# A change to a kernel

A Trainium2 kernel in raw Bass. Each change is traced through the code before it is run; then its result is given, and at the end why.

## The kernel

This version passes the check below. Parts that the changes do not touch are left out, as marked.

~~~python
from contextlib import ExitStack
import concourse.bass as bass
from concourse import mybir
ALU = mybir.AluOpType
ACT = mybir.ActivationFunctionType
F32 = mybir.dt.float32
I32 = mybir.dt.int32
BF16 = mybir.dt.bfloat16
AX = mybir.AxisListType.X
P = 128
D = 256
EPS = 1e-5
ALPHA = 0.1
LAYERS = 5
GRP = 4
RING = 16
SCOL = 8
LOG_P = 7
FAR = 2.0 ** 96
def build(nc, x, src, dst, etype, norm, w_rel, w_comp, w_loop, h_bias, w_qkv, w_mix0, b_mix0,
# ... lines 21 to 23 left out
    NT = -(-N // P)
# ... lines 25 to 28 left out
    R = w_comp.shape[0]
    NB = w_comp.shape[1]
    HID = w_f1.shape[1]
    HB = HID // P
    NX = w_e1.shape[0]
# ... lines 34 to 38 left out
    J1 = -(-E1 // P)
    J2 = -(-E2 // P)
    T1 = -(-2 * ((E1 + NT * (2 * P - 1)) // (2 * P)) // RING) * RING
    T2 = -(-2 * ((E2 + NT * (2 * P - 1)) // (2 * P)) // RING) * RING
# ... lines 43 to 46 left out
    bins1 = dram("bins1", (P * T1 + P * J1, W1R), I32)
    bins2 = dram("bins2", (P * T2 + P * J2, W2R), I32)
    hr = dram("hr", (NP, R * D))
    feat = dram("feat", (NP, D))
    rows20 = dram("rows20", (NP, C20))
    hr_rows = hr.rearrange("n (r o) -> (n r) o", r=R)
    with ExitStack() as ctx:
# ... lines 54 to 57 left out
        TW = NT * D
        big = sb("big", [P, 3 * TW])
        r_agg, r_xt, r_x = big[:, 0:TW], big[:, TW:2 * TW], big[:, 2 * TW:3 * TW]
        agg = r_agg.rearrange("p (t n) -> p t n", t=NT)
        xt = r_xt.rearrange("p (t h n) -> p t h n", t=NT, h=2)
        y0 = r_xt.rearrange("p (t n) -> p t n", t=NT)
        xs = r_x.rearrange("p (t n) -> p t n", t=NT)
        ring = sb("ring", [P, RING, D])
        sel = sb("sel", [P, RING, P])
        tab1 = sb("tab1", [P, T1 + RING, W1R], I32)
        pay2 = sb("pay2", [P, J2 * (W2R + 1)], I32)
        tab2x = pay2[:, 0:(T2 + RING) * W2R].rearrange("p (t w) -> p t w", w=W2R)
        tab2 = pay2[:, 0:T2 * W2R].rearrange("p (t w) -> p t w", w=W2R)
        hit1 = sb("hit1", [1, T1 // 2], I32)
        hit2 = sb("hit2", [1, T2 // 2], I32)
        ringf = ring[:, :, :].rearrange("p s n -> p (s n)")
        tabf = tab1[:, :, :].rearrange("p t w -> p (t w)").bitcast(F32)
        idx = sb("idx", [P, RING, 1], I32)
        idx2 = idx[:, :, 0]
        scat = sb("scat", [P, 2, SCOL, 4], I32)
        iota_r = sb("iota_r", [P, P])
        ident = sb("ident", [P, P])
        ones = sb("ones", [P, P])
        before = sb("before", [P, P])
# ... lines 82 to 89 left out
        sm_i = sb("sm_i", [P, 2, 64], I32)
# ... lines 91 to 96 left out
        pb = [ctx.enter_context(nc.psum_tensor(f"pb{i}", [P, 512], F32)) for i in range(8)]
        def cut(region, at, shape, dt=F32):
            n = 1
            for s in shape:
                n *= s
            v = region[:, at:at + (n if dt is not BF16 else n // 2)]
            if dt is not F32:
                v = v.bitcast(dt)
            if len(shape) == 2:
                v = v.rearrange("p (a b) -> p a b", a=shape[0])
# ... lines 107 to 118 stand in the diff
        FILL = T1 // 8
        fill1 = cut(r_agg, 4 * R * D + J1 * (W1R + 1), [FILL * W1R], I32)
# ... lines 121 to 128 stand in the diff
        x_t1, x_t2 = cut(ringf, 2560, [D]), cut(ringf, 2816, [D])
        m_max = cut(ringf, 3072, [16])
        f_w1, f_w2 = cut(r_agg, 0, [2, HID]), cut(r_agg, 2 * HID, [HB, D])
# ... lines 132 to 135 left out
        f_key = cut(r_agg, 8 * HID + 1600, [16], I32)
# ... lines 137 to 146 left out
        a_g = cut(r_ax, 0, [T2, C20])
        a_selT = cut(r_ax, T2 * C20, [RING, P])
        a_far = cut(r_ax, T2 * C20 + RING * P, [4 * P], BF16)
        a_nsel = sel[:, :, :].rearrange("p s n -> p (s n)").bitcast(BF16)[:, 0:RING * P].rearrange(
            "p (s n) -> p s n", s=RING)
        a_sel = (sel, cut(tabf, 0, [RING, P]))
        a_lo = [cut(ringf, 3500 + RING * b, [RING]) for b in range(2)]
        a_g20 = cut(ringf, 0, [RING, C20])
        a_rows = cut(ringf, 320, [NT, C20])
        a_row = cut(ringf, 1300, [5, 16])
        a_wg = cut(ringf, 1380, [2, 16])
        a_am = cut(ringf, 1412, [NT, 8])
        a_mx = cut(ringf, 1804, [NT, 4])
        a_sum = cut(ringf, 2000, [NT, C20])
        a_msg = cut(ringf, 2980, [RING, C20])
        a_z, a_ee, a_z2 = (cut(ringf, 3300 + 64 * i, [RING, 4]) for i in range(3))
        e_w1, e_w2 = cut(r_agg, 0, [NX, 2 * XH]), cut(r_agg, 4096, [NX, XB * D])
        e_ht = cut(r_agg, 8192, [2, XB, 512])
        e_b1 = cut(r_agg, 12288, [NX * XB])
        gates = cut(tabf, 0, [NT, NX])
        e_b2 = tabf[0:1, 256:256 + NX * D].rearrange("p (e n) -> p e n", e=NX)
# ... lines 168 to 171 left out
        def S(name):
            if name not in names:
                names[name] = sem(name)
            return names[name]
        def tiles(eng, body):
            body(0, 0, 0, True, False)
            body(1, 0, 1, True, False)
            with eng.Fori(1, NT // 2, 1) as pair:
                body(pair * 2, pair * 2, 0, False, False)
                body(pair * 2 + 1, pair * 2, 1, False, False)
            body(NT - 1, NT - 1, 0, False, True)
        def col(v):
            return bass.ds(v, 1)
        def node(a, t):
            return a[:, t, :] if isinstance(t, int) else a[:, col(t), :].rearrange("p a n -> p (a n)")
        def bc(a, shape):
            return a.broadcast_to(shape)
        def one(a, t):
            return a[:, t:t + 1] if isinstance(t, int) else a[:, col(t)]
# ... lines 191 to 193 left out
        GRAPHS = {
# ... lines 195 to 197 left out
        def ln_vector(dve, k, extra=None, store_sem=None):
            v = nc.vector
            with dve.Fori(0, NT, 1) as t:
                v.bn_stats(st[:, col(t), :].rearrange("p a n -> p (a n)"), node(xs, t))
# ... lines 202 to 216 left out
            def body(t, te, slot, first, last):
                if not first:
                    dve.wait_ge(S("ln_turned"), t + (k * NT - 1))
                    if store_sem is not None:
                        dve.wait_ge(store_sem[slot], 8 * te)
                v.tensor_scalar(xn[:, slot, :], node(xs, t), one(mean, t), one(rstd, t),
# ... lines 223 to 226 left out
            tiles(dve, body)
# ... lines 228 to 245 left out
        def ln_tensor(pe, k):
            def body(t, te, slot, first, last):
# ... lines 248 to 254 left out
            tiles(pe, body)
        def ln_scalar(act, k):
            root_scalar(act, "ln", sm[:, 2, 0:NT], sm[:, 0, 0:NT], k + 1)
            def body(t, te, slot, first, last):
                act.wait_ge(S("ln_turned"), t + (k * NT + 1))
                nc.scalar.copy(xtile(t), pb[slot][:, 0:D]).then_inc(S("ln_xt"), 1)
            tiles(act, body)
        def bin_vector(dve, k):
            v = nc.vector
# ... lines 264 to 283 stand in the diff
            counts, off, tot = sm[:, 0, :], sm[:, 1, :], sm[:, 2, :]
            ntile, incl, base = sm[:, 3, 0:NT], sm[:, 4, 0:NT], sm[:, 5, 0:NT]
            v.memset(counts, 0.0)
            dve.drain()
            with dve.Fori(0, NT, 1) as h:
                v.tensor_scalar(mask, hi, iota_r[:, col(h)], None, ALU.is_equal)
                dve.drain()
                v.tensor_reduce(counts[:, col(h)], mask, AX, ALU.add)
# ... lines 292 to 294 left out
            v.tensor_scalar(sm_i[:, 0, 0:NT], pb[1][:, 0:NT], float(2 * P - 1), None, ALU.add)
            dve.drain()
            v.tensor_scalar(sm_i[:, 1, 0:NT], sm_i[:, 0, 0:NT], LOG_P + 1, None, ALU.logical_shift_right)
# ... lines 298 to 300 left out
            v.tensor_tensor_scan(incl, ones[:, 0:NT], ntile, 0.0, ALU.mult, ALU.add)
            dve.drain()
            v.tensor_tensor(base, incl, ntile, ALU.subtract)
            dve.drain()
            v.tensor_copy(sm[:, 11, 0:NT], base)
            v.scalar_tensor_tensor(out=off[:, 0:NT], in0=base, scalar=float(2 * P), in1=pb[0][:, 0:NT],
                                   op0=ALU.mult, op1=ALU.add)
            v.drain().then_inc(S("base"), 1)
            with dve.Fori(0, NT, 1) as h:
                v.tensor_scalar(mask, hi, iota_r[:, col(h)], None, ALU.is_equal)
                dve.drain()
                v.tensor_tensor_scan(scan, on, mask, off[:, col(h)], ALU.mult, ALU.add)
                dve.drain()
                v.tensor_tensor(scan, scan, mask, ALU.mult)
# ... lines 315 to 329 stand in the diff
            v.tensor_tensor(rank, rank, mask, ALU.mult)
            dve.drain()
            v.tensor_tensor(pay[:, :, 0], scan, rank, ALU.add)
# ... lines 333 to 336 left out
            v.tensor_scalar(it_ge[0:NT, 0:T // 2], it_row[0:NT, 0:T // 2], sm[0:NT, 6, 0:1], None, ALU.is_ge)
            v.drain().then_inc(S("atleast"), 1)
            dve.wait_ge(S("hits"), k)
            for i, c in enumerate(range(0, T // 2, 512)):
                w = min(512, T // 2 - c)
                v.tensor_scalar(q["hit"][0:1, c:c + w], pb[3 + i][0:1, 0:w], -1.0, None, ALU.add)
            v.drain().then_inc(S(f"hit{k}"), 1)
        def bin_tensor(pe, k):
            T = GRAPHS[k]["T"]
            pe.wait_ge(S("counts"), k)
            nc.tensor.matmul(pb[0][:, 0:64], before[:, :], sm[:, 0, :], start=True, stop=True)
            nc.tensor.matmul(pb[1][:, 0:64], ones[:, :], sm[:, 0, :], start=True,
                             stop=True).then_inc(S("offsets"), 1)
            pe.wait_ge(S("base"), k)
            nc.tensor.transpose(pb[2][0:NT, 0:P], sm[:, 11, 0:NT], ident[:, :]).then_inc(S("baseT"), 1)
            pe.wait_ge(S("atleast"), k)
            for i, c in enumerate(range(0, T // 2, 512)):
                w = min(512, T // 2 - c)
                mm = nc.tensor.matmul(pb[3 + i][0:1, 0:w], ones[0:NT, 0:1], it_ge[0:NT, c:c + w],
                                      start=True, stop=True)
            mm.then_inc(S("hits"), 1)
        def scatter_plan(k):
            n = GRAPHS[k]["J"]
            return n, n // (2 * SCOL), n % (2 * SCOL)
        def scatter_pool(pool, k):
            q = GRAPHS[k]
            W = q["W"]
            pay = q["pay"].rearrange("p (j w) -> p j w", w=W + 1)
# ... lines 365 to 367 left out
            def body(it, g, cnt, first):
                if not first:
                    pool.wait_ge(S(f"scat{k}_{g}"), it * (16 * SCOL))
                at = it * (2 * SCOL) + g * SCOL
                nc.gpsimd.tensor_copy(scat[:, g, 0:cnt, 0:W + 1], pay[:, bass.ds(at, cnt), :])
# ... lines 373 to 391 left out
        NIT1, NIT2 = T1 // RING, T2 // RING
        NG = RING // GRP
        def gather_pool(pool, ph, nit, table, dst_of, layer=None):
            def body(it):
                for g in range(NG):
                    pool.wait_ge(S(ph + "_idx"), it * NG + (g + 1))
                    pool.nop(nofuse=True)
# ... lines 399 to 404 left out
        def stage_idx(act, ph, tab, it, g, need):
            act.wait_ge(S(ph + "_used"), need)
            at = it * RING + g * GRP
            nc.scalar.copy(idx2[:, g * GRP:g * GRP + GRP],
                           tab[:, bass.ds(at, GRP), 0]).then_inc(S(ph + "_idx"), 1)
        def build_sel(dve, ph, tab, word, it):
            for g in range(NG):
                for c in range(GRP):
                    s = g * GRP + c
                    lo = tab[:, bass.ds(it * RING + s, 1), word].bitcast(F32)
                    ins = nc.vector.tensor_scalar(sel[:, s, :], iota_r[:, :], lo, None, ALU.is_equal)
                ins.then_inc(S(ph + "_sel"), 1)
        block = ctx.enter_context(nc.Block())
        @block.sync
        def _(sp):
# ... lines 420 to 425 stand in the diff
            sp.wait_ge(S("fills"), 1)
            for i in range(8):
                for k, f, FL in ((1, fill1, FILL), (2, fill2, FILL2)):
                    q = GRAPHS[k]
                    rows = q["bins"][0:P * q["T"], :].rearrange("(p t) w -> p (t w)", p=P)
                    n = FL * q["W"]
                    sp.dma_start(rows[:, i * n:(i + 1) * n], f).then_inc(S(f"filled{k}"), 16)
            for i in range(NB):
                sp.dma_start(w_base[:, i, :].rearrange("p (h o) -> p h o", h=2),
                             w_rel[i].rearrange("(h p) o -> p h o", p=P)).then_inc(S("w_rel"), 16)
            sp.dma_start(sm[:, 10, 0:R * NB], w_comp.rearrange("r b -> (r b)").partition_broadcast(P)).then_inc(S("w_rel"), 16)
# ... lines 437 to 455 stand in the diff
            sp.dma_start(m_out, w_mix0).then_inc(S("w_mix0"), 16)
            sp.wait_ge(S("x1"), 1)
# ... lines 458 to 470 left out
            def put_feat0(t, te, slot, first, last):
                sp.wait_ge(S("ln_normed"), t + (2 * NT + 1))
                sp.dma_start(feat[bass.ds(t * P, P), :], xn[:, slot, :]).then_inc(S(f"f0_put{slot}"), 16)
            tiles(sp, put_feat0)
            scattered(sp, 2)
            sp.dma_start(tab2, bins2[0:P * T2, :].rearrange("(p t) w -> p t w", p=P)).then_inc(S("tab2"), 16)
            with sp.Fori(0, LAYERS, 1) as layer:
                with sp.Fori(0, NT // 7, 1) as c:
                    sp.wait_ge(S("gc_out"), layer * NT + c * 7 + 7)
                    sp.dma_start(feat[bass.ds(c * (7 * P), 7 * P), :].rearrange("(t p) d -> p t d", p=P),
                                 agg[:, bass.ds(c * 7, 7), :]).then_inc(S("gc_put"), 16)
# ... lines 482 to 490 left out
            for e in range(NX):
# ... lines 492 to 498 left out
            sp.dma_start(out[(NT - 1) * P:N, :], xs[0:LAST, NT - 1, :]).then_inc(S("out"), 16)
            sp.wait_ge(S("out"), 32)
# ... lines 501 to 510 stand in the diff
                g.memset(f, 0)
# ... lines 512 to 518 stand in the diff
            g.iota(k_spare[2], [[1, J2]], base=P * T2, channel_multiplier=J2)
            g.memset(ident[:, :], 0.0)
            g.memset(xs[:, NT - 1, :], 0.0)
            g.memset(tab1[:, T1:T1 + RING, :], 0)
            g.memset(ones[:, :], 1.0)
# ... lines 524 to 529 left out
            g.tensor_copy(iota_r[:, :], ii)
            g.tensor_copy(it_row, it_ge.bitcast(I32))
            g.affine_select(out=ident[:, :], in_=ident[:, :], compare_op=ALU.not_equal, fill=1.0, base=0,
                            pattern=[[1, P]], channel_multiplier=-1)
            g.affine_select(out=before[:, :], in_=before[:, :], compare_op=ALU.is_gt, fill=0.0, base=0,
                            pattern=[[1, P]], channel_multiplier=-1)
            g.affine_select(out=valid[:, :], in_=valid[:, :], compare_op=ALU.is_ge, fill=0.0, base=N - 1,
                            pattern=[[-P, NT]], channel_multiplier=-1)
            for m, w in ((mask32, 32), (mask64, 64)):
                v = m[:, :].rearrange("p (g c) -> p g c", c=w)
                g.affine_select(out=v, in_=v, compare_op=ALU.is_ge, fill=0.0, base=0,
                                pattern=[[-w, P // w], [0, w]], channel_multiplier=1)
                pool.drain()
                g.affine_select(out=v, in_=v, compare_op=ALU.is_ge, fill=0.0, base=w - 1,
# ... lines 544 to 561 left out
            with pool.Fori(0, NIT2 // 2, 1) as q:
                for b in range(2):
                    n = q * 2 + b
                    pool.wait_ge(S("gb_mm"), n + 1)
                    pool.nop(nofuse=True)
# ... lines 567 to 572 left out
        def stage_pass(act, ph, evac=None, mms=1, start=None):
# ... lines 574 to 578 left out
            def body(t, te, slot, first, last):
                if not last:
                    if not (isinstance(t, int) and t == 0):
                        act.wait_ge(S(ph + "_mm"), t * mms)
                    stage(t + 1, 1 - slot)
                if evac is not None:
                    evac(t, te, slot, first, last)
            tiles(act, body)
        @block.scalar
        def _(act):
            a = nc.scalar
# ... lines 590 to 596 stand in the diff
                    a.copy(hstage[:, slot, c * 512:c * 512 + 512], pb[4 + c][:, :]).then_inc(S("hr_act"), 1)
            stage_pass(act, "hr", hr_evac, mms=4)
            act.wait_ge(S("tab1"), 16)
# ... lines 600 to 612 left out
            def m0_evac(t, te, slot, first, last):
# ... lines 614 to 625 left out
            act.sem_inc(S("fh_act"), 4)
# ... lines 627 to 643 left out
            with act.Fori(0, LAYERS, 1) as layer:
                act.wait_ge(S("gc_tab"), layer + 1)
# ... lines 646 to 650 left out
                                       tab1[:, bass.ds(it * RING + g * GRP, GRP), 0]).then_inc(S("gc_idx"), 1)
                act.wait_ge(S("gc_summed"), layer + 1)
# ... lines 653 to 665 stand in the diff
            stage_pass(act, "gt")
            act.wait_ge(S("tab2"), 16)
# ... lines 668 to 673 left out
            with act.Fori(0, NIT2, 1) as it:
                for g in range(NG):
# ... lines 676 to 681 left out
                    act.nop(nofuse=True)
                    a.copy(a_g[:, bass.ds(it * RING + g * GRP, GRP), :], a_g20[:, g * GRP:g * GRP + GRP, :])
                    if g:
                        act.wait_ge(S("ga_dmm"), it * RING + g * GRP)
                        act.nop(nofuse=True)
                        ga_idx(it + 1, g - 1)
                act.wait_ge(S("ga_dmm"), it * RING + RING)
                act.nop(nofuse=True)
# ... lines 690 to 709 left out
            act.wait_ge(S("w_moe"), 16 * (3 * NX + 1))
            act.sem_inc(S("eh_act"), 4)
            def xgelu(c, width):
                for e in range(NX):
                    for b in range(XB):
                        n = e * XB + b
                        act.wait_ge(S("eh_mm"), c * (NX * XB) + n + 1)
# ... lines 717 to 721 left out
        def mm2(out_, slot, rhs, n, last=True, start=True):
            for h in range(2):
                m = nc.tensor.matmul(out_, xn[:, slot, h * P:h * P + P], rhs(h), start=(h == 0 and start),
                                     stop=(h == 1 and last))
            return m
        @block.tensor
        def _(pe):
# ... lines 729 to 735 stand in the diff
                pe.wait_ge(S("st"), t + (0 * NT + 1))
# ... lines 737 to 746 stand in the diff
                    pe.wait_ge(S("rg_sel"), it * NG + (g + 1))
                    pe.wait_ge(S("rg_scaled"), it * NG + (g + 1))
                    pe.wait_ge(S("rg_added"), it * NG + (g + 1))
                    for c in range(GRP):
                        s = g * GRP + c
                        k, h = s // 2 % 4, c % 2
                        te_.matmul(pb[k][:, 0:D], sel[:, s, :], ring[:, s, :], start=(h == 0), stop=(h == 1))
                        m = te_.matmul(pb[4 + k][:, 0:1], sel[:, s, :], ones[:, 0:1], start=(h == 0), stop=(h == 1))
# ... lines 755 to 773 left out
                               start=(h == 0), stop=(h == 1))
            m.then_inc(S("kt_mm"), 1)
# ... lines 776 to 787 stand in the diff
                r = LAST if last else P
# ... lines 789 to 794 stand in the diff
                m = te_.transpose(pb[0][:, h * P:h * P + P], m_qkv[:, h, 0:P], ident[:, :])
            pe.wait_ge(S("m0_ctx"), 1)
# ... lines 797 to 802 left out
            def x1_body(t, te, slot, first, last):
# ... lines 804 to 806 left out
                for i, w in enumerate((wl, wm)):
                    mm2(pb[2 * i + slot][:, 0:D], slot, lambda h: w[:, h, :], D, last=False)
                    m = te_.matmul(pb[2 * i + slot][:, 0:D], ones[0:1, :], brow[0:1, i, :], start=False, stop=True)
                m.then_inc(S("x1_mm"), 1)
            tiles(pe, x1_body)
            ln_tensor(pe, 1)
            pe.wait_ge(S("w_ffn"), 16 * 6)
            with pe.Fori(0, 32, 1) as i:
                pe.wait_ge(S("th_cnt"), i + 1)
                te_.matmul(pb[7][:, 0:1], ones[:, :], f_cnt[:, 0:1], start=True, stop=True).then_inc(S("th_mm"), 1)
            pe.wait_ge(S("th_eq"), 1)
            te_.matmul(pb[4][:, 0:NT], ones[:, :], f_gt[:, 0:NT], start=True, stop=True)
            te_.matmul(pb[5][:, 0:NT], before[:, :], f_eq[:, 0:NT], start=True, stop=True)
            te_.matmul(pb[6][:, 0:NT], ones[:, :], f_eq[:, 0:NT], start=True, stop=True).then_inc(S("th_pre"), 1)
            pe.wait_ge(S("coef"), 1)
            pe.wait_ge(S("ln_xt"), 2 * NT)
            def ffn(c, n):
# ... lines 824 to 833 left out
                for j in range(n):
# ... lines 835 to 838 left out
                    te_.matmul(pb[4 + j][:, 0:D], ones[0:1, :], brow[0:1, 0, :], start=False,
# ... lines 840 to 847 left out
            for i, w in enumerate(g_w[0:3]):
                for ih in range(2):
                    for oh in range(2):
                        at = (0, D, 0)[i] + oh * P
                        m = te_.transpose(pb[(0, 0, 2)[i] + ih][:, at:at + P],
# ... lines 853 to 855 left out
            def kv1(t, te, slot, first, last):
                pe.wait_ge(S("st"), t + (3 * NT + 1))
                if not first:
# ... lines 859 to 869 stand in the diff
                r = LAST if last else P
                for h in range(2):
                    m = te_.matmul(pb[2 + slot][:, h * P:h * P + P], g_kv[0:r, slot, D + h * P:D + h * P + P],
# ... lines 873 to 878 stand in the diff
                m = te_.matmul(pb[4 + h][:, 0:D], g_acc[:, h, :], g_wo[:, h, :], start=True, stop=True)
            m.then_inc(S("g_am"), 1)
# ... lines 881 to 887 left out
            def y0_body(t, te, slot, first, last):
# ... lines 889 to 891 left out
                mm2(pb[slot][:, 0:D], slot, lambda h: wm[:, h, :], D, last=False)
                te_.matmul(pb[slot][:, 0:D], ones[0:1, :], brow[0:1, 0, :], start=False, stop=True)
                mm2(pb[2 + slot][:, 0:D], slot, lambda h: wl[:, h, :], D).then_inc(S("y0_mm"), 1)
            tiles(pe, y0_body)
            pe.sem_inc(S("gc_used"), NG)
            pe.sem_inc(S("gc_mm"), 1)
            with pe.Fori(0, LAYERS, 1) as layer:
                with pe.Fori(0, NIT1, 1) as it:
                    for g in range(NG):
# ... lines 901 to 904 left out
                        for pair in (2 * g, 2 * g + 1):
                            for h in range(2):
                                for s in (2 * pair, 2 * pair + 1):
                                    m = te_.matmul(pb[pair % 4][:, h * P:h * P + P], ring[:, s, h * P:h * P + P],
                                                   sel[:, s, :], start=(s % 2 == 0), stop=(s % 2 == 1))
                        m.then_inc(S("gc_used"), 1)
                def fin(t, te, slot, first, last):
                    pe.wait_ge(S("gc_st"), layer * NT + t + 1)
                    pe.wait_ge(S("gc_fin"), layer * NT + t + 1)
                    mm2(pb[4 + slot][:, 0:D], slot, lambda h: wl[:, h, :], D).then_inc(S("gc_mm"), 1)
                tiles(pe, fin)
# ... lines 916 to 918 left out
            def gt(t, te, slot, first, last):
# ... lines 920 to 923 left out
            tiles(pe, gt)
            pe.wait_ge(S("rows"), 1)
            pe.sem_inc(S("ga_red"), 8)
            with pe.Fori(0, NIT2, 1) as it:
                for s in range(RING):
# ... lines 929 to 934 left out
                    for h in range(HEADS):
                        m = te_.matmul(pb[s % 8][:, h * P:h * P + P], bc(a_g20[:, s, 16 + h:17 + h], [P, P]),
# ... lines 937 to 946 left out
            def node_values(n, hits):
                for s in range(RING):
                    if s % GRP == 0:
                        pe.wait_ge(S("gb_selT"), n * NG + (s // GRP + 1))
                    m = te_.matmul(pb[2][:, s * 8:s * 8 + 8], a_selT[:, s, :], node(a_am, hits[s // 2]), start=True, stop=True)
                m.then_inc(S("gb_eg"), 1)
            def pe_hits(n):
                return nc.values_load_multi_w_load_instructions(
                    hit2[0:1, bass.ds(n * (RING // 2), RING // 2)], engines=(mybir.EngineType.PE,),
# ... lines 956 to 968 left out
            pe.sem_inc(S("gb_mm"), 2)
# ... lines 970 to 978 left out
            pe.wait_ge(S("w_moe"), 16 * (3 * NX + 1))
            pe.wait_ge(S("ln_xt"), 5 * NT)
            def moe(c, n):
                def hidden(e):
                    for b in range(XB):
                        pe.wait_ge(S("eh_act"), c * (NX * XB) + e * XB + b + 1)
# ... lines 985 to 992 left out
                def output(e):
                    pe.wait_ge(S("eh_act"), c * (NX * XB) + (e + 1) * XB + 4)
                    for j in range(n):
                        pe.wait_ge(S("eo_dve"), c * (4 * NX) + e * n + j + 1 + (4 - n))
# ... lines 997 to 999 left out
                        te_.matmul(pb[4 + j][:, 0:D], ones[0:1, :], e_b2[0:1, e, :], start=False,
                                   stop=True).then_inc(S("eo_mm"), 1)
                for e in range(NX):
# ... lines 1003 to 1005 left out
                output(NX - 1)
# ... lines 1007 to 1010 left out
        def _(dve):
            v = nc.vector
# ... lines 1013 to 1020 stand in the diff
                for r in range(R):
                    c = sm[:, 10, r * NB + b:r * NB + b + 1]
                    base = w_base[:, b, :].rearrange("p (h o) -> p h o", h=2)
                    if b == 0:
                        v.tensor_scalar(w4[:, :, r, :], base, c, None, ALU.mult)
                    else:
                        v.scalar_tensor_tensor(out=w4[:, :, r, :], in0=base, scalar=c, in1=w4[:, :, r, :],
                                               op0=ALU.mult, op1=ALU.add)
                dve.drain()
# ... lines 1030 to 1042 stand in the diff
            dve.wait_ge(S("filled1"), 16 * 8)
            dve.wait_ge(S("filled2"), 16 * 8)
            v.memset(r_agg, 0.0)
# ... lines 1046 to 1048 left out
            dve.sem_inc(S("rg_added"), 2)
# ... lines 1050 to 1053 left out
            with dve.Fori(0, NIT1, 1) as it:
                hits = hits_of(hit1, it)
                build_sel(dve, "rg", tab1, 1, it)
                for g in range(NG):
                    dve.wait_ge(S("rg_used"), it * NG + (g + 1 + NG))
                    for pair in (2 * g, 2 * g + 1):
                        o, dg = node(agg, hits[pair]), one(deg, hits[pair])
# ... lines 1061 to 1065 left out
            def red(c, slot):
                dve.wait_ge(S("kt_mm"), c + 1)
                v.tensor_reduce(m_max[:, col(c)] if not isinstance(c, int) else m_max[:, c:c + 1],
# ... lines 1069 to 1082 left out
            def m0_add(t, te, slot, first, last):
# ... lines 1084 to 1086 left out
            tiles(dve, m0_add)
# ... lines 1088 to 1098 left out
            def x1(t, te, slot, first, last):
                dve.wait_ge(S("x1_mm"), t + 1)
                v.tensor_tensor(x_t1, node(agg, t), pb[slot][:, 0:D], ALU.add)
                v.tensor_tensor(x_t2, node(xs, t), pb[2 + slot][:, 0:D], ALU.add)
                v.drain().then_inc(S("x1_dve"), 1)
                v.scalar_tensor_tensor(out=node(xs, t), in0=x_t1, scalar=0.0, in1=x_t2, op0=ALU.max, op1=ALU.add)
# ... lines 1105 to 1181 left out
            dve.sem_inc(S("fo_dve"), 4)
            def ffn_out(c, n):
                for j in range(n):
                    t = c * 4 + j
                    dve.wait_ge(S("fo_mm"), t + 1)
                    v.scalar_tensor_tensor(out=node(xs, t), in0=pb[4 + j][:, 0:D], scalar=one(coef, t), in1=node(xs, t),
# ... lines 1188 to 1202 left out
            def kv_stats(t, te, slot, first, last):
                dve.wait_ge(S("k1_mm"), t + 1)
                for i in range(8):
                    o = g_st[:, t * 8 + i, :] if isinstance(t, int) else node(g_st, t * 8 + i)
                    ins = v.bn_stats(o, pb[slot][:, i * 64:i * 64 + 64])
                ins.then_inc(S("k1_dve"), 1)
            tiles(dve, kv_stats)
# ... lines 1210 to 1221 left out
            def kv_norm(t, te, slot, first, last):
# ... lines 1223 to 1229 left out
                v.tensor_tensor(o, pb[slot][:, :].rearrange("p (g n) -> p g n", g=8), bc(m, sh), ALU.subtract)
                dve.drain()
                v.tensor_tensor(o, o, bc(r, sh), ALU.mult)
                dve.drain()
# ... lines 1234 to 1244 stand in the diff
            v.drain().then_inc(S("g_ctx"), 1)
            dve.wait_ge(S("g_am"), 1)
            for h in range(2):
# ... lines 1248 to 1253 left out
            def y0_part(t, te, slot, first, last):
                dve.wait_ge(S("y0_mm"), t + 1)
                v.tensor_tensor(node(xs, t), node(xs, t), pb[slot][:, 0:D], ALU.add)
                v.tensor_scalar(node(y0, t), pb[2 + slot][:, 0:D], ALPHA, None, ALU.mult)
                v.drain().then_inc(S("y0_dve"), 1)
            tiles(dve, y0_part)
            v.memset(r_agg, 0.0)
            v.drain().then_inc(S("gc_tab"), 1)
            dve.sem_inc(S("gc_added"), 2)
            dve.sem_inc(S("gc_fin"), 2)
            with dve.Fori(0, LAYERS, 1) as layer:
                with dve.Fori(0, NIT1, 1) as it:
                    n = layer * (NIT1 * NG) + it * NG
                    hits = hits_of(hit1, it)
                    build_sel(dve, "gc", tab1, 1, it)
                    for g in range(NG):
                        dve.wait_ge(S("gc_used"), n + (g + 1 + NG))
                        for pair in (2 * g, 2 * g + 1):
                            o = node(agg, hits[pair])
# ... lines 1273 to 1276 left out
                def fin(t, te, slot, first, last):
                    dve.wait_ge(S("gc_mm"), layer * NT + t + 1 + 1)
                    v.scalar_tensor_tensor(out=node(agg, t), in0=pb[4 + slot][:, 0:D], scalar=one(deg, t),
# ... lines 1280 to 1287 stand in the diff
            ln_vector(dve, 3)
            dve.wait_ge(S("w_gat"), 16 * 6)
            def gt(t, te, slot, first, last):
                dve.wait_ge(S("gt_mm"), t + 1)
                o = a_rows[:, t, 0:16] if isinstance(t, int) else a_rows[:, col(t), 0:16].rearrange("p a n -> p (a n)")
                v.tensor_copy(o, pb[slot][:, 0:16]).then_inc(S("gt_dve"), 1)
            tiles(dve, gt)
# ... lines 1295 to 1298 left out
            for i, o in ((0, a_rows[:, :, 16:20]), (1, a_am[:, :, 0:4])):
                v.tensor_tensor(tmp, a_rows[:, :, 0:16], bc(a_row[:, i, :].unsqueeze(1), sh3), ALU.mult)
# ... lines 1301 to 1308 left out
            with dve.Fori(0, NIT2, 1) as it:
                hits = hits_of(hit2, it)
# ... lines 1311 to 1317 left out
                for pair in range(RING // 2):
                    o = node(a_mx, hits[pair])
# ... lines 1320 to 1333 left out
            v.tensor_tensor(tmp4, a_rows[:, :, 0:16].rearrange("p t (h e) -> p t h e", h=HEADS),
                            bc(a_sum[:, :, 16:20].unsqueeze(3), sh_e), ALU.mult)
# ... lines 1336 to 1423 left out
            dve.sem_inc(S("eo_dve"), 4)
            def moe_out(c, n):
                for e in range(NX):
                    for j in range(n):
                        t = c * 4 + j
                        dve.wait_ge(S("eo_mm"), c * (4 * NX) + e * n + j + 1)
# ... lines 1430 to 1463 left out
~~~

## The check

Each version is built for the chip and then run in the instruction-level simulator with its race detector on. The run must end, and the outputs must be finite and agree with the reference within bounds. A version can fail by a data race, a semaphore race, a deadlock, NaN or inf, wrong values, a read of memory that it has not written, or a refusal by the build. The simulator fills memory that was never written with NaN and refuses most reads of bytes that still belong to an earlier tile.

## Change 1, to the kernel above

~~~diff
--- before.py
+++ after.py
@@ -107,12 +107,12 @@
             if len(shape) == 3:
                 v = v.rearrange("p (a b c) -> p a b c", a=shape[0], b=shape[1])
             return v
-        J = max(J1, J2)
-        k_dst, k_hi, k_one, k_mask = (cut(r_xt, i * J, [J], I32 if i == 0 else F32) for i in range(4))
-        k_scan, k_rank = (cut(r_xt, i * J, [J]) for i in (4, 5))
-        k_ti, k_tj, k_src, k_et, k_nm = (cut(r_xt, i * J, [J], F32 if i == 10 else I32)
-                                         for i in (6, 7, 8, 9, 10))
-        k_spare = {1: cut(r_x, NB * 2 * D, [J1], I32), 2: cut(r_x, NB * 2 * D + J, [J2], I32)}
+        k_arr = {1: [cut(r_xt, i * J1, [J1]) for i in range(9)]}
+        k_arr[2] = [cut(r, at, [J2]) for r in (ringf, sel[:, :, :].rearrange("p s n -> p (s n)"), tabf)
+                    for at in (0, J2)]
+        k_dst, k_src, k_et, k_nm = ({k: k_arr[k][i].bitcast(dt) for k in k_arr if i < len(k_arr[k]) and (i < 6 or k == 1)}
+                                    for i, dt in ((0, I32), (4, I32), (6, I32), (7, F32)))
+        k_spare = {1: k_arr[1][5].bitcast(I32), 2: k_arr[2][5].bitcast(I32)}
         w_all = cut(r_agg, 0, [2, R * D])
         hstage = cut(r_agg, 2 * R * D, [2, R * D])
         pay1 = cut(r_agg, 4 * R * D, [J1 * (W1R + 1)], I32)
@@ -121,8 +121,8 @@
         FILL2 = T2 // 8
         fill2 = cut(r_agg, 4 * R * D + J1 * (W1R + 1) + FILL * W1R, [FILL2 * W2R], I32)
         w_base = cut(r_x, 0, [NB, 2 * D])
-        it_row = cut(ringf, 0, [T2 // 2])
-        it_ge = cut(ringf, T2 // 2, [T2 // 2])
+        it_row = cut(ringf, 2 * J2, [T2 // 2])
+        it_ge = cut(ringf, 2 * J2 + T2 // 2, [T2 // 2])
         m_qkv = cut(ringf, 0, [2, 3 * P])
         m_out, m_cx, m_nr, m_qT, m_a = (cut(ringf, 768 + 256 * i, [D]) for i in range(5))
         m_ek, m_vv = cut(ringf, 2048, [2, P]), cut(ringf, 2304, [2, P])
@@ -264,20 +264,22 @@
             q = GRAPHS[k]
             n, T, W = q["J"], q["T"], q["W"]
             pay = q["pay"].rearrange("p (j w) -> p j w", w=W + 1)
-            d_i, hi, on, mask = k_dst[:, 0:n], k_hi[:, 0:n], k_one[:, 0:n], k_mask[:, 0:n]
-            scan, rank, ti, tj = k_scan[:, 0:n], k_rank[:, 0:n], k_ti[:, 0:n], k_tj[:, 0:n]
-            s_i = k_src[:, 0:n]
+            d_i, hi, ti_late = k_dst[k], k_arr[k][0], k_arr[k][0].bitcast(I32)
+            ti, mask = k_arr[k][1].bitcast(I32), k_arr[k][1]
+            tj, scan = k_arr[k][2].bitcast(I32), k_arr[k][2]
+            rank = k_arr[k][3]
+            s_i, tj_late = k_src[k], k_arr[k][4].bitcast(I32)
+            on = bc(ones[:, 0:1], [P, n])
             v.tensor_scalar(ti, d_i, LOG_P, None, ALU.logical_shift_right)
             v.tensor_scalar(tj, d_i, P - 1, None, ALU.bitwise_and)
-            v.memset(on, 1.0)
             v.memset(rank, 0.0)
             dve.drain()
             v.tensor_copy(hi, ti)
             v.tensor_copy(pay[:, :, 2].bitcast(F32), tj)
             if k == 1:
-                v.scalar_tensor_tensor(out=pay[:, :, 1], in0=s_i, scalar=float(R), in1=k_et[:, 0:n],
+                v.scalar_tensor_tensor(out=pay[:, :, 1], in0=s_i, scalar=float(R), in1=k_et[1],
                                        op0=ALU.mult, op1=ALU.add)
-                v.tensor_copy(pay[:, :, 3].bitcast(F32), k_nm[:, 0:n])
+                v.tensor_copy(pay[:, :, 3].bitcast(F32), k_nm[1])
             else:
                 v.tensor_scalar(pay[:, :, 1], s_i, float(N - 1), None, ALU.min)
             dve.drain()
@@ -315,15 +317,14 @@
                 dve.drain()
                 v.tensor_tensor(rank, rank, scan, ALU.add)
                 dve.drain()
-            v.tensor_scalar(ti, rank, -1.0, 0.0, ALU.add, ALU.max)
+            v.tensor_scalar(ti_late, rank, -1.0, 0.0, ALU.add, ALU.max)
             v.tensor_scalar(mask, rank, 0.0, None, ALU.is_equal)
             dve.drain()
-            v.tensor_scalar(tj, ti, LOG_P, None, ALU.logical_shift_right)
-            v.tensor_scalar(s_i, ti, P - 1, None, ALU.bitwise_and)
-            dve.drain()
-            v.scalar_tensor_tensor(out=scan, in0=s_i, scalar=float(T), in1=tj, op0=ALU.mult, op1=ALU.add)
-            dve.drain()
-            v.tensor_copy(rank, k_spare[k][:, 0:n])
+            v.tensor_scalar(tj_late, ti_late, LOG_P, None, ALU.logical_shift_right)
+            v.tensor_scalar(tj, ti_late, P - 1, None, ALU.bitwise_and)
+            dve.drain()
+            v.scalar_tensor_tensor(out=scan, in0=tj, scalar=float(T), in1=tj_late, op0=ALU.mult, op1=ALU.add)
+            v.tensor_copy(rank, k_spare[k])
             dve.drain()
             v.tensor_tensor(rank, rank, scan, ALU.subtract)
             dve.drain()
@@ -420,6 +421,7 @@
             sp.wait_ge(S("edges_cleared"), 1)
             for d, s in ((k_dst, dst), (k_src, src), (k_et, etype), (k_nm, norm)):
                 full = (P - 1) * J1
+                d = d[1]
                 sp.dma_start(d[0:P - 1, 0:J1], s[0:full].rearrange("(p j) -> p j", j=J1)).then_inc(S("edges1"), 16)
                 sp.dma_start(d[P - 1:P, 0:E1 - full],
                              s[full:E1].rearrange("(p j) -> p j", p=1)).then_inc(S("edges1"), 16)
@@ -437,19 +439,18 @@
             sp.dma_start(wl[:, :, :], w_loop.rearrange("(h p) o -> p h o", p=P)).then_inc(S("w_rel"), 16)
             for i, b in enumerate((h_bias, b_mix0)):
                 sp.dma_start(brow[0:1, i, :], b.rearrange("(a o) -> a o", a=1)).then_inc(S("w_rel"), 16)
-            sp.wait_ge(S("hit1"), 1)
-            sp.dma_start(k_src[:, 0:J2], gat_edges[0].rearrange("(p j) -> p j", p=P)).then_inc(S("edges2"), 16)
-            sp.dma_start(k_dst[:, 0:J2], gat_edges[1].rearrange("(p j) -> p j", p=P)).then_inc(S("edges2"), 16)
+            sp.dma_start(k_src[2], gat_edges[0].rearrange("(p j) -> p j", p=P)).then_inc(S("edges2"), 16)
+            sp.dma_start(k_dst[2], gat_edges[1].rearrange("(p j) -> p j", p=P)).then_inc(S("edges2"), 16)
             sp.wait_ge(S("w_all"), 1)
             sp.dma_start(xs[:, 0:NT - 1, :], x[0:(NT - 1) * P, :].rearrange("(t p) d -> p t d", p=P)).then_inc(S("x"), 16)
             sp.dma_start(xs[0:LAST, NT - 1, :], x[(NT - 1) * P:N, :]).then_inc(S("x"), 16)
             def put_hr(t, te, slot, first, last):
-                sp.wait_ge(S("hr_act"), 2 * t + 2)
-                sp.wait_ge(S("hr_dve"), 2 * t + 2)
+                sp.wait_ge(S("hr_act"), 4 * t + 4)
                 rows = hr[bass.ds(t * P, P), :]
                 sp.dma_start(rows, hstage[:, slot, :]).then_inc(S(f"hr_put{slot}"), 16)
             tiles(sp, put_hr)
             scattered(sp, 1)
+            sp.wait_ge(S("binned2"), 1)
             sp.dma_start(tab1[:, 0:T1, :], bins1[0:P * T1, :].rearrange("(p t) w -> p t w", p=P)).then_inc(S("tab1"), 16)
             sp.wait_ge(S("rg_done"), 1)
             sp.dma_start(m_qkv, w_qkv.rearrange("(h p) o -> p h o", p=P)).then_inc(S("w_mix0"), 16)
@@ -501,10 +502,10 @@
         @block.gpsimd
         def _(pool):
             g = nc.gpsimd
-            g.memset(k_dst[:, 0:J1], NX * 4096)
-            g.memset(k_src[:, 0:J1], 0)
-            g.memset(k_et[:, 0:J1], 0)
-            g.memset(k_nm[:, 0:J1], 0.0)
+            g.memset(k_dst[1], NX * 4096)
+            g.memset(k_src[1], 0)
+            g.memset(k_et[1], 0)
+            g.memset(k_nm[1], 0.0)
             pool.drain().then_inc(S("edges_cleared"), 1)
             for f, W in ((fill1, W1R), (fill2, W2R)):
                 fv = f.rearrange("p (t w) -> p t w", w=W)
@@ -512,7 +513,7 @@
                 pool.drain()
                 g.memset(fv[:, :, 1].bitcast(F32), -1.0)
             pool.drain().then_inc(S("fills"), 1)
-            ii = cut(ringf, 3000, [P], I32)
+            ii = cut(ringf, 2 * J2 + T2, [P], I32)
             g.iota(ii, [[1, P]], base=0, channel_multiplier=0)
             g.iota(it_ge.bitcast(I32), [[1, T2 // 2]], base=0, channel_multiplier=0)
             g.iota(k_spare[1], [[1, J1]], base=P * T1, channel_multiplier=J1)
@@ -590,7 +591,7 @@
             act.wait_ge(S("consts"), 5)
             ln_scalar(act, 0)
             def hr_evac(t, te, slot, first, last):
-                for c in (0, 2):
+                for c in range(4):
                     act.wait_ge(S("hr_mm"), t * 4 + c + 1)
                     if c == 0 and not first:
                         act.wait_ge(S(f"hr_put{slot}"), 8 * te)
@@ -653,13 +654,18 @@
                 base = layer * NT
                 def stage(t, slot):
                     a.copy(xn[:, slot, :], node(agg, t)).then_inc(S("gc_st"), 1)
+                def relu(t):
+                    act.wait_ge(S("gc_fin"), base + t + 2 + 1)
+                    act.nop(nofuse=True)
+                    a.activation(node(agg, t), node(agg, t), ACT.Relu).then_inc(S("gc_out"), 1)
                 def finish(t, te, slot, first, last):
                     if not last:
                         act.wait_ge(S("gc_mm"), base + t + 1)
                         stage(t + 1, 1 - slot)
-                    act.wait_ge(S("gc_fin"), base + t + 2 + 1)
-                    act.nop(nofuse=True)
-                    a.activation(node(agg, t), node(agg, t), ACT.Relu).then_inc(S("gc_out"), 1)
+                    if not (isinstance(t, int) and t == 0):
+                        relu(t - 1)
+                    if last:
+                        relu(t)
                 stage(0, 0)
                 tiles(act, finish)
             ln_scalar(act, 3)
@@ -729,7 +735,6 @@
             te_ = nc.tensor
             pe.wait_ge(S("consts"), 5)
             bin_tensor(pe, 1)
-            bin_tensor(pe, 2)
             ln_tensor(pe, 0)
             pe.wait_ge(S("ln_xt"), 1 * NT)
             def hr_body(t, te, slot, first, last):
@@ -737,10 +742,12 @@
                 zero = isinstance(t, int) and t == 0
                 for c in range(4):
                     if not zero:
-                        pe.wait_ge(S("hr_act" if c % 2 == 0 else "hr_dve"), 2 * t - 1 + c // 2)
+                        pe.wait_ge(S("hr_act"), 4 * t - 3 + c)
                     mm2(pb[4 + c][:, :], slot, lambda h: w_all[:, h, c * 512:c * 512 + 512],
                         512).then_inc(S("hr_mm"), 1)
             tiles(pe, hr_body)
+            pe.wait_ge(S("hr_act"), 4 * NT)
+            bin_tensor(pe, 2)
             pe.sem_inc(S("rg_used"), NG)
             with pe.Fori(0, NIT1, 1) as it:
                 for g in range(NG):
@@ -776,12 +783,15 @@
             pe.wait_ge(S("m0_neg"), 1)
             te_.matmul(pb[2][0:1, 0:P], m_max[:, 14:15], ident[:, :], start=True, stop=True).then_inc(S("m0_row"), 1)
             pe.wait_ge(S("m0_max"), 1)
-            def m0_body(t, te, slot, first, last):
+            def m0_kv(t, slot, fresh=False):
                 pe.wait_ge(S("st"), t + (1 * NT + 1))
-                if not first:
+                if not fresh:
                     pe.wait_ge(S("m0_ev"), t - 1)
                 mm2(pb[slot][:, 0:D], slot, lambda h: m_qkv[:, h, P:3 * P], D, last=False)
                 te_.matmul(pb[slot][:, 0:D], ones[0:1, :], m_nr[0:1, :], start=False, stop=True).then_inc(S("m0_mm"), 1)
+            def m0_body(t, te, slot, first, last):
+                if not last:
+                    m0_kv(t + 1, 1 - slot, fresh=isinstance(t, int) and t == 0)
                 pe.wait_ge(S("m0_ev"), t + 1)
                 if not first:
                     pe.wait_ge(S("m0_add"), t - 1)
@@ -789,6 +799,7 @@
                 te_.matmul(pb[2 + slot][:, 0:P], m_vv[0:r, slot, :], m_ek[0:r, slot, :], start=True, stop=True)
                 te_.matmul(pb[2 + slot][:, P:P + 1], m_ek[0:r, slot, :], ones[0:r, 0:1], start=True,
                            stop=True).then_inc(S("m0_cx"), 1)
+            m0_kv(0, 0, fresh=True)
             tiles(pe, m0_body)
             pe.wait_ge(S("m0_add"), NT)
             for h in range(2):
@@ -859,11 +870,14 @@
                     pe.wait_ge(S("k1_dve"), t - 1)
                 mm2(pb[slot][:, :], slot, lambda h: g_kvw[:, h, :], 512).then_inc(S("k1_mm"), 1)
             tiles(pe, kv1)
-            def kv2(t, te, slot, first, last):
+            def kv2_mm(t, slot, fresh=False):
                 pe.wait_ge(S("st"), t + (4 * NT + 1))
-                if not first:
+                if not fresh:
                     pe.wait_ge(S("k2_kv"), t - 1)
                 mm2(pb[slot][:, :], slot, lambda h: g_kvw[:, h, :], 512).then_inc(S("k2_mm"), 1)
+            def kv2(t, te, slot, first, last):
+                if not last:
+                    kv2_mm(t + 1, 1 - slot, fresh=isinstance(t, int) and t == 0)
                 pe.wait_ge(S("k2_kv"), t + 1)
                 if not first:
                     pe.wait_ge(S("k2_add"), t - 1)
@@ -873,6 +887,7 @@
                                    g_kv[0:r, slot, h * P:h * P + P], start=True, stop=True)
                 m.then_inc(S("k2_cx"), 1)
             pe.wait_ge(S("k1_dve"), NT)
+            kv2_mm(0, 0, fresh=True)
             tiles(pe, kv2)
             pe.wait_ge(S("g_ctx"), 1)
             for h in range(2):
@@ -1013,8 +1028,6 @@
             dve.wait_ge(S("consts"), 5)
             dve.wait_ge(S("edges1"), 16 * 8)
             bin_vector(dve, 1)
-            dve.wait_ge(S("edges2"), 32)
-            bin_vector(dve, 2)
             dve.wait_ge(S("w_rel"), 16 * (NB + 4))
             w4 = w_all.rearrange("p h (r o) -> p h r o", r=R)
             for b in range(NB):
@@ -1030,13 +1043,8 @@
             v.drain().then_inc(S("w_all"), 1)
             dve.wait_ge(S("x"), 32)
             ln_vector(dve, 0)
-            def hr_evac(t, te, slot, first, last):
-                for c in (1, 3):
-                    dve.wait_ge(S("hr_mm"), t * 4 + c + 1)
-                    if c == 1 and not first:
-                        dve.wait_ge(S(f"hr_put{slot}"), 8 * te)
-                    v.tensor_copy(hstage[:, slot, c * 512:c * 512 + 512], pb[4 + c][:, :]).then_inc(S("hr_dve"), 1)
-            tiles(dve, hr_evac)
+            dve.wait_ge(S("edges2"), 32)
+            bin_vector(dve, 2)
             scattered(dve, 1)
             dve.wait_ge(S("hr_put0"), 16 * ((NT + 1) // 2))
             dve.wait_ge(S("hr_put1"), 16 * (NT // 2))
@@ -1234,11 +1242,15 @@
                 v.tensor_tensor(o, o, g_gam, ALU.mult)
                 dve.drain()
                 v.tensor_tensor(o, o, g_bet, ALU.add).then_inc(S("k2_kv"), 1)
+                if not (isinstance(t, int) and t == 0):
+                    add_context(t - 1, 1 - slot)
+            def add_context(t, slot):
                 dve.wait_ge(S("k2_cx"), t + 1)
                 acc = g_acc.rearrange("p h n -> p (h n)")
                 v.tensor_tensor(acc, acc, pb[2 + slot][:, 0:D], ALU.add)
                 v.drain().then_inc(S("k2_add"), 1)
             tiles(dve, kv_norm)
+            add_context(NT - 1, 0)
             for h in range(2):
                 v.scalar_tensor_tensor(out=g_acc[:, h, :], in0=g_acc[:, h, :], scalar=1.0 / N, in1=mask64[:, :],
                                        op0=ALU.mult, op1=ALU.mult)
@@ -1280,8 +1292,9 @@
                                            in1=node(y0, t), op0=ALU.mult, op1=ALU.add).then_inc(S("gc_fin"), 1)
                 tiles(dve, fin)
                 dve.wait_ge(S("gc_put"), layer * (16 * (NT // 7)) + 16 * (NT // 7))
+                dve.sem_inc(S("gc_tab"), 1)
                 v.memset(r_agg, 0.0)
-                v.drain().then_inc(S("gc_tab"), 1)
+                dve.drain()
             dve.wait_ge(S("f5"), 16)
             v.tensor_tensor(r_x, r_x, r_xt, ALU.add)
             dve.drain()
~~~

### Trace

1. Hunks in order.
- Binning arrays: graph 1 in `r_xt` (9×J1); graph 2 in `ringf` (0, J2), `sel` (0, J2), `tabf` (0, J2). `k_spare[k]` is index 5.
- `it_row`, `it_ge`, `ii` move behind 2·J2 in `ringf`.
- `bin_vector`: `hi` aliases `d_i`, `ti` aliases `mask`, `tj` aliases `scan`, `on` becomes a broadcast of `ones[:, 0:1]`; one drain is removed.
- Sync: the `hit1` wait before the `edges2` loads is removed; `put_hr` waits `hr_act` 4t+4; a new wait `S("binned2")` precedes the `tab1` load.
- Pool: memsets renamed.
- Scalar: `hr_evac` copies all four banks pb[4..7]; the gc `relu` is delayed one tile.
- Tensor: `bin_tensor(pe, 2)` moves behind the hr loop; m0 and kv2 matmuls are issued one tile ahead.
- Vector: `bin_vector(dve, 2)` moves behind `ln_vector(dve, 0)`; its `hr_evac` goes; `add_context` is delayed one tile; `gc_tab` is raised before `v.memset(r_agg, 0.0)`.

2. Graph 2 layout. `k_dst[2]` = ringf[0:J2], index 1 = ringf[J2:2·J2], indices 2 and 3 in `sel`, `k_src[2]` = tabf[0:J2], `k_spare[2]` = tabf[J2:2·J2]. `it_row` starts at 2·J2, `it_ge` ends at 2·J2+T2, `ii` follows. These are disjoint. J2 and T2 are not printed as numbers, so the fit in 4096 columns cannot be summed. The removed `hit1` wait guarded buffers shared by both graphs; these are now separate, so the early loads have no graph 1 reader to collide with. Do they meet `g.memset(tab1[:, T1:T1 + RING, :], 0)`? That writes columns from 3·T1 or more of `tabf`. With `pay2` holding (T2+16)·W2R words in J2·(W2R+1), and the sizes not printed, the overlap cannot be tested.

3. Aliases in `bin_vector`. `ti` and `tj` read `d_i`, then `dve.drain()`, then `v.tensor_copy(hi, ti)` overwrites `d_i`: ordered. `ti` and `tj` are read before the next printed `dve.drain()`, and `mask` and `scan` are written after it. Late part: `ti_late` overwrites `hi` after the loop's final drain. `tj_late` overwrites `s_i`, last read into `pay[:, :, 1]`. `scalar_tensor_tensor(out=scan, in0=tj, ...)` is in place on the same bytes, with an int32 input and an fp32 output of equal width. The removed drain lay between that op and `v.tensor_copy(rank, k_spare[k])`; the two share no bytes, and the reads of `rank` for `ti_late` and `mask` are behind an earlier drain. `ones` is written by Pool before `consts`, which Vector waits for. Whether the builder accepts a step-0 operand in `tensor_tensor_scan` is not visible, and the Trainium skill does not say.

4. `binned2`. The `tab1` load overwrites `k_src[2]` and `k_spare[2]`, so it needs the end of binning. Who raises `binned2`? No printed line increments it, and the diff adds none. Lines 333 to 336, directly after `v.tensor_tensor(pay[:, :, 0], scan, rank, ALU.add)`, and Pool's lines 365 to 367 are left out; the signal from binning to `scatter_pool` is therefore unseen. `S()` creates any unknown name, so a name that is never incremented would hang Sync. The printed lines neither confirm nor refute this.

5. hr phase. For NT odd (NT//7 chunks and `a_rows` of 980 = NT·20 words give NT = 49). Scalar raises `hr_act` four times per tile, reaching 196. Tensor at t=1, c=0 waits 4−3+0 = 1, the copy of pb[4] for tile 0; at t=48, c=3 it waits 192, the copy of pb[7] for tile 47. Sync waits 4t+4: 4 for t=0, 196 for t=48. `hr_put{slot}` at t=2 needs 16, tile 0's store. The counts agree.

6. Moved `bin_tensor(pe, 2)`. It writes pb[0..3] and possibly pb[4]. `hr_act` ≥ 196 covers pb[4..7], and `ln_xt` ≥ NT covers Scalar's reads of pb[0], pb[1]. Vector reaches `counts` 2 after `ln_vector(dve, 0)` and waits for offsets until the hr loop ends. Does hr depend on Vector? Tensor needs `st`, `hr_act`; Scalar needs `hr_put` from Sync; Sync needs `w_all`, already raised. No cycle arises. Do `sm` rows collide? Scalar's root of row 2 into row 0 is consumed inside `ln_vector` before `v.memset(counts, 0.0)`; row 10 is used up before `w_all`. Then the rg phase: `sel`, `ring` and `tab1` are written only after the `tab1` load. `ring` also holds `it_row`/`it_ge`, used after the last `pay` write: Vector writes `it_ge`, Tensor reads it under `atleast` 2. The gathers into `ring` need `rg_idx`, which Scalar raises after `rg_used`, and `pe.sem_inc(S("rg_used"), NG)` follows `bin_tensor(pe, 2)`. That is a sequencer increment, and the Trainium skill (PSUM — Partial Sum Buffer) says such an increment fires on dispatch, not completion. So the read of `it_ge` (from column 2·J2+T2/2) is ordered against the first gathers only by waits in left-out lines, if at all. This stays an open risk of a race.

7. m0 lookahead. Order: kv(0), kv(1), cx(0), kv(2), cx(1). kv(t+1) waits `m0_ev` ≥ t, the evacuation of tile t−1 from the same bank; for t=1 this is 1, tile 0 in pb[0]. `st` for tile t+1: Scalar's body(t) waits `m0_mm` ≥ t, stages t+1, then evacuates t. Tensor waits for st(t+1) before cx(t); Scalar's evacuation of t may wait on cx(t−2) only, already issued. The chain advances. At t=47 kv(48) goes to slot 0, and the last body issues none.

8. kv2 lookahead. kv2_mm(t+1) waits `k2_kv` ≥ t. Vector: norm(t) raises `k2_kv` to t+1, then add(t−1) waits `k2_cx` ≥ t. Tensor: cx(t) waits `k2_kv` ≥ t+1 and `k2_add` ≥ t−1, that is add(t−2), run in Vector's body t−1. Is `g_kv[slot]` overwritten by norm(t) while cx(t−2) reads it? add(t−2) waited for `k2_cx` ≥ t−1 in body t−1, which closes it. `add_context(48, 0)` matches slot 0 of the last tile.

9. gc `relu`. body(t) stages t+1, then relu(t−1) waits `gc_fin` ≥ base+t+2; with the preset 2, fin(t−1) gives exactly that. The last body runs relu(47), relu(48): 49 increments per layer, in order.

10. Early `gc_tab`. Vector raises it after `gc_put` is complete, which implies all relus finished and `feat` is stored, so the gathers are ordered. Does anyone touch `agg` during the memset? Vector's adds follow `dve.drain()`. Scalar's `stage` reads come after `gc_summed`, Sync's after `gc_out`. In the last layer `v.tensor_tensor(r_x, r_x, r_xt, ...)` follows the drain. The memset itself is behind the `gc_put` wait.

11. Weighing. No printed line gives a certain fault. Open points, by when they are met: builder acceptance of the broadcast `on`, the size fits, the unseen increment of `binned2` (a hang if missing), and the `it_ge` read against the first `ring` gathers. The riskiest new access is the `tab1` load over `k_src[2]`/`k_spare[2]`, closed by `sp.wait_ge(S("binned2"), 1)`. The forecast is a pass, with a race or a hang as the next most likely outcomes.

Verdict before the run: it passes the check (chance of passing: 57 in 100).

### Result

The version failed with a data race.

~~~text
RaceCondition: Single-core race (core 0)
WRITE(ring) without proper synchronization with prior op READ(ring) which is PE instruction #498, but this WRITE is only synchronized with PE instructions through #497. The current op is SDMA packets on SWDGE queue 0 (qPoolDynamic) engines 0,1,2,3,4,5,6,7,8,9,10,11,12,13,14,15 (#792 on engine 0).
Prior Instruction I-2543 :  PE Matmult wait:S[atleast]>=2 out=[dt.float32@pb3_set:[[512, 1], [1, 512]]] in=[dt.float32@ring_set+2608:[[4096, 49], [1, 512]], dt.float32@ones_set:[[128, 49], [1, 1]]] start_tensor_calc=True stop_tensor_calc=True tile_size=(64, 32) tile_position=(0, 0) 
Current Instruction I-541 :  PL DMACopy out=[dt.float32@ring_set+2560:[[4096, 128], [1, 256]]] in=[dt.float32@hr_set:[[256, 50176], [1, 256]], dt.int32@idx_set+10:[[16, 128], [1, 1]], R[Pool_last_index_539]] queue=qPoolDynamic mode=Copy oob_is_err=True cce_op=AluOpType.bypass single_packet=False ant_dge_precooked=False  update:S[rg_got2]+=16
~~~

## Trying a fix

Step 6 left open the `it_ge` read against the first `ring` gathers; that is the fault. PE #498 under `atleast` 2 reads `ring` from column 2608; the `rg_got2` gather writes 2560 to 2815. Waiting for `hit2` before the `tab1` load supplies the missing completion, because Vector raises it after `hits`.

~~~diff
--- before.py
+++ after.py
@@ -451,5 +451,5 @@
             tiles(sp, put_hr)
             scattered(sp, 1)
-            sp.wait_ge(S("binned2"), 1)
+            sp.wait_ge(S("hit2"), 1)
             sp.dma_start(tab1[:, 0:T1, :], bins1[0:P * T1, :].rearrange("(p t) w -> p t w", p=P)).then_inc(S("tab1"), 16)
             sp.wait_ge(S("rg_done"), 1)
~~~

Vector waits for `hits` 2 and drains before `hit2`. The `tab1` load then follows the PE read, and Scalar waits for `tab1` before it stages indices for the gathers. Vector's earlier reads of `k_src[2]` and `k_spare[2]` stay covered too. No cycle appears: all hr stores precede this wait, and graph 2 binning needs nothing after it in Sync's printed order. A later race in the lookahead or early `gc_tab` may have been hidden. Chance of passing: 80 in 100.

The patched version passed the check.

The pass confirms that waiting for `hit2` closes the reported race; the patched version was not run on a chip. It cures the fault and keeps the change except its new wait for `binned2`, which it replaces. The calls that stage the first `rg` indices stand in left-out lines 600 to 612, so their place behind Scalar's `tab1` wait cannot be read in the printed code; the pass agrees with it. It gives up the overlap of the `tab1` load with the last part of graph 2's binning. A wait for `hits` 2 on Tensor before `pe.sem_inc(S("rg_used"), NG)` is another place to mend, which no run tested.

## Why change 1 failed

The deciding rule comes from the Trainium skill (PSUM — Partial Sum Buffer): an increment attached to the engine instruction, or to a drain, signals completion, while a sequencer instruction can fire once earlier work is dispatched. In the passing kernel `bin_tensor(pe, 2)` stood before the hr loop, so `hr_mm`, `hr_act`, `put_hr` and the `tab1` load ordered the read.

On a chip the same pair is unordered, and a gather landing early would corrupt `it_ge` and so `hit2`. How often that happens was not run.

The trace in hindsight. Step 6 named the exact pair and the rule, then stopped at "This stays an open risk of a race." Step 11 listed it last among the open points, in the order they are met, and called the `tab1` load the riskiest access, "closed by `sp.wait_ge(S("binned2"), 1)`". It checked that wait only for `k_src[2]` and `k_spare[2]`, and the forecast assumed that untouched waits would cover `ring`.

The printed code pointed the other way. The only printed completion signal that covers that matmul before the rg loop is `mm.then_inc(S("hits"), 1)`, passed on as `hit2`. No printed wait from Sync through Scalar's `tab1` wait and `stage_idx` to `gather_pool` names either one. That should have outranked a pass.

Step 4's possible hang is answered: the gathers ran behind the `tab1` load, so `binned2` was raised. The broadcast `on` builds and stays in the patched version, whose pass also settles the size fits of step 2 for this check. Step 2's "3·T1 or more" holds: graph 1 writes `pay[:, :, 3]` in rows of `W1R + 1` words, so `W1R` is at least 3.

To carry over. When a phase is moved later so that it ends just before a buffer it borrows is reused, take its last access to each borrowed buffer and follow waits from the next writer back to an increment that fires only when that access has completed, such as one attached to that instruction, to a later matmul where the access is a matmul's, or to a drain behind it where it is an engine instruction. A bare `sem_inc` behind a matmul does not by itself close that chain.
